# A change to a kernel

A Trainium2 kernel in raw Bass. Each change is traced through the code before it is run; then its result is given, and at the end why.

## The kernel

This version passes the check below. Parts that the changes do not touch are left out, as marked.

~~~python
import math
from contextlib import ExitStack
import concourse.bass as bass
from concourse import mybir
from concourse.alu_op_type import AluOpType as ALU
F32 = mybir.dt.float32
I32 = mybir.dt.int32
ACT = mybir.ActivationFunctionType
AX = mybir.AxisListType
P = 128
TILE = 128
GROUP = 2 * TILE
Q = 4
ITER = Q * GROUP
PAIR = 2 * GROUP
WIN = 32
NB = 5
S, V = 64, 32
D = S + 3 * V
EPS = 1e-5
INV_SQRT = lambda d: 1.0 / float(d) ** 0.5
class Layer:
    def __init__(self, vector_products, hidden, chunks):
        self.k = vector_products
        self.wn = 2 * S + V * self.k
        self.hidden = hidden
# ... lines 27 to 40 stand in the diff
    L0 = Layer(3, 64, [(S, P, slice(1, 4), 0), (S + P, P, slice(1, 4), 3), (S + 2 * P, 96, slice(0, 1), 6),
# ... lines 42 to 51 stand in the diff
        def sem(name):
            return ctx.enter_context(nc.semaphore(name))
        acc = sb("acc", [P, n_pad * U0])
        attr = sb("attr", [P, n_tiles, 4])
        rel = sb("rel", [P, n_pairs, 4])
        first = sb("first", [P, n_pairs], I32)
        flag = sb("flag", [P, 8], I32)
# ... lines 59 to 73 stand in the diff
        idx = sb("idx", [P, 2, 2 * Q], I32)
        prod = sb("prod", [P, Q, 2, L0.pn])
        rows = sb("rows", [P, Q, 2, D])
        hot = sb("hot", [P, 2, 4, WIN])
        whot = sb("whot", [P, 2, 4, WIN, 4])
        stage = sb("stage", [P, 2, U0 * P])
        xs = sb("xs", [S, NB, P])[:]
        xv = sb("xv", [96, NB, P])[:]
        xs_flat, xv_flat = (a.rearrange("p t n -> p (t n)") for a in (xs, xv))
# ... lines 83 to 90 stand in the diff
        tv = sb("tv", [96, NB, 2, P])[:]
        h_out = sb("h_out", [P, NB, D])[:]
        base = sb("base", [P, NB, D])[:]
        gates = sb("gates", [P, NB, 96])
        coef = sb("coef", [P, n_steps, 3, NB])
# ... lines 96 to 101 stand in the diff
        pre_ps = ps[:, 0:NB * 256].rearrange("p (t c) -> p t c", t=NB)
        turned = ps[:, 3 * 512:3 * 512 + NB * 3 * P].rearrange("p (t k c) -> p t k c", t=NB, k=3)
        LIN_BANKS = (7, 0, 1, 2, 7)
# ... lines 105 to 111 stand in the diff
        first_spread = sem("first_spread")
        setup_step = sem("setup_step")
        far_found = sem("far_found")
# ... lines 115 to 127 stand in the diff
        n1_lin, n1_lin_used, n1_stored = sem("n1_lin"), sem("n1_lin_used"), sem("n1_stored")
        n2_in, n2_staged, n2_tile, n2_scaled = sem("n2_in"), sem("n2_staged"), sem("n2_tile"), sem("n2_scaled")
        n2_summed, n2_out, n2_stored = sem("n2_summed"), sem("n2_out"), sem("n2_stored")
        var_ready = [sem("n1_var"), sem("n2_var")]
        std_ready = [sem("n1_std"), sem("n2_std")]
        chain = [sem("n1_chain"), sem("n2_chain")]
        passed = sem("passed")
        block = ctx.enter_context(nc.Block())
        def wait(eng, s, value):
            if not isinstance(value, int) or value > 0:
                eng.wait_ge(s, value)
        def hold(eng, s, value):
# ... lines 140 to 150 stand in the diff
            end = count - 1 if peel_last else count
            if end > first:
                with eng.Fori(first, end) as i:
                    body(i)
            if peel_last:
                body(count - 1)
        def spread(ap, axis, n):
            ap = ap.unsqueeze(axis)
# ... lines 159 to 201 stand in the diff
            (r1[96:128, R1S + 256:R1S + 384], comp[64:96, 0:128]),
            (r1[0:32, R1S + 384:R1S + 512], comp[64:96, 0:128]),
            (r1[0:64, R1W:R1W + 64], comp[0:64, 128:192]),
        ]
        for k in range(3):
# ... lines 207 to 213 stand in the diff
        first_f = setup[0:1, 3 * n_tiles:3 * n_tiles + n_pairs]
        o = 3 * n_tiles + n_pairs
        far_max = setup[:, o:o + 1]
        far_row = setup[0:1, o + 1:o + 2]
# ... lines 218 to 234 stand in the diff
            (r0[:, R0B:R0C].rearrange("p (k m c) -> p k m c", k=3, m=2)[:, :, 1], c0 * INV_SQRT(128)),
            (r0[:, R0C:R0D], c0 * INV_SQRT(128)), (r0[:, R0D:R0D + 96], c0 * INV_SQRT(96)),
# ... lines 237 to 243 stand in the diff
            ap = ap[bass.ds(j, 1)]
            return ap.rearrange("o p c -> (o p) c" if len(ap.shape) == 3 else "o p t c -> (o p) t c")
        def step_rows(dram):
            return dram.rearrange("(j t p) c -> j p t c", t=NB, p=P)
        def coef_of(table, j, m):
# ... lines 249 to 262 stand in the diff
            link(dve.tensor_reduce(stat[:, 0], z, AX.X, ALU.add))
            link(dve.tensor_scalar(stat[:, 1], stat[:, 0], 1.0 / D, None, ALU.mult))
            link(dve.tensor_tensor(z, z, spread(stat[:, 1], 2, D), ALU.subtract))
            link(dve.tensor_tensor(scratch, z, z, ALU.mult))
# ... lines 267 to 269 left out
        def deviation(act, l, j):
            act.wait_ge(var_ready[l], j + 1)
            act.activation(stat[:, 1], stat[:, 2], ACT.Sqrt, bias=eps[:], scale=1.0 / D).then_inc(std_ready[l], 1)
        class Link:
            def __init__(self, eng, s, start):
                self.eng, self.s, self.start, self.n = eng, s, start, 0
            def __call__(self, ins_):
                self.n += 1
                ins_.then_inc(self.s, 1)
                self.eng.wait_ge(self.s, self.start + self.n)
        class Edge:
            def __init__(self, n):
                self.loaded = sem(f"e{n}_loaded")
                self.mixed = sem(f"e{n}_mixed")
                self.hidden = sem(f"e{n}_hidden")
                self.weights = sem(f"e{n}_weights")
                self.index = [sem(f"e{n}_index{p}") for p in range(2)]
                self.rows = [sem(f"e{n}_rows{q}") for q in range(Q)]
                self.hot = sem(f"e{n}_hot")
                self.whot = sem(f"e{n}_whot")
                self.prod = sem(f"e{n}_prod")
# ... lines 291 to 295 left out
        def edge_loads(sp, l):
            e = edge[l]
            used = P if l == 0 else 10
            cols = ITER // 2 if l == 0 else ITER
            def nodes(i, par):
                sp.dma_start(idx[:, par], at(ins["src"], i)).then_inc(e.index[par], 16)
            def features(i):
                s = at(edge_feats[l], i)
                if l == 0:
                    sp.dma_start(edge_in[:, 0:512], s).then_inc(e.loaded, 16)
                else:
                    sp.dma_start(edge_in[0:10, 0:512], s[0]).then_inc(e.loaded, 16)
                    sp.dma_start(edge_in[32:42, 0:512], s[1]).then_inc(e.loaded, 16)
            def body(i, par):
                hold(sp, e.mixed, i)
                features(i)
                for q in range(Q):
                    hold(sp, e.rows[q], 32 * i)
                nodes(i + 1, par)
# ... lines 315 to 323 left out
        def edge_gathers(pool, l):
            e = edge[l]
            def body(i, par):
                hold(pool, e.index[par], 8 * i + 16 - 8 * par)
                for q in range(Q):
                    hold(pool, e.prod, i * Q + q - Q + 1)
                    for h in range(2):
                        pool.indirect_dma_start(
# ... lines 332 to 338 stand in the diff
            scale = INV_SQRT(64) if l == 0 else 1.0
            def body(i):
                act.wait_ge(e.mixed, i + 1)
                for q in range(Q):
                    wait(act, e.weights, (i - 1) * Q + q + 1)
                    act.activation(hidden[:, q * wide:(q + 1) * wide], hid_ps[:, q * wide:(q + 1) * wide], ACT.Silu,
                                   scale=scale).then_inc(e.hidden, 1)
# ... lines 346 to 349 left out
        def edge_tensor(pe, l, layer, general):
# ... lines 351 to 353 left out
            def mix(i):
                pe.wait_ge(e.loaded, loads * i + loads)
                wait(pe, e.hidden, Q * i)
                if l == 0:
                    pe.matmul(bank[0], w1_0[:], edge_in[:, 0:512], start=True, stop=True).then_inc(e.mixed, 1)
# ... lines 359 to 362 left out
            def radial(i, q):
                pe.wait_ge(e.hidden, i * Q + q + 1)
                wait(pe, e.prod, i * Q + q - 1)
                w = weights_of(q)
                for h in range(2):
                    if l == 0:
                        r = slice(64 * h, 64 * h + 64)
                        mm = pe.matmul(w[:, h, 0:layer.wn], hidden[r, q * P:(q + 1) * P], w2_0[r], start=True,
                                       stop=True)
                    else:
                        c = (2 * q + h) * P
                        mm = pe.matmul(w[:, h, 0:layer.wn], hidden[:, c:c + P], w2_1[:], start=True, stop=True)
                mm.then_inc(e.weights, 1)
            def sums(q, slot):
                o = bank[4 + slot][:, 0:WIN * layer.units].rearrange("p (n u) -> p n u", u=layer.units)
                for h in range(2):
                    t = 2 * (q % 2) + h
                    for m, (c, size, attrs, u) in enumerate(layer.chunks):
                        count = len(range(4)[attrs])
                        mm = pe.matmul(o[0:size, :, u:u + count], prod[:, q, h, c:c + size],
                                       whot[:, slot, t, :, attrs], start=(t == 0 and m == 0),
                                       stop=(t == 3 and m == len(layer.chunks) - 1), skip_group_check=True)
                mm.then_inc(e.agg, 1)
            def lagged(i, q):
# ... lines 387 to 390 left out
                if m % 2 == 0:
                    pe.wait_ge(e.whot, (i * Q + q - lag - m) // 2 + m // 2 + 1 if isinstance(i, int)
                               else i * 2 + (q - lag + 1) // 2 + 1)
                    w = (n // 2 - 1) if isinstance(i, int) else i * 2 + (q - lag) // 2 - 1
                    wait(pe, e.added, w)
                pe.wait_ge(e.prod, n + 1)
                sums(m, m // 2)
            def body(i, last=False):
                for q in range(Q):
                    radial(i, q)
                    if q == 1 and not last:
                        mix(i + 1)
                    if not general:
                        lagged(i, q)
                    elif q % 2 == 1:
                        w = i * 2 + q // 2
                        hold(pe, e.prod, i * Q + q + 1)
                        with pe.Fori(0, n_win) as v:
                            pe.wait_ge(e.whot, w * n_win + v + 1)
                            sums(q - 1, 0)
                            sums(q, 0)
# ... lines 412 to 418 left out
        def edge_vector(dve, l, layer, general):
            e = edge[l]
            U = layer.units
            def weighted_hot(w, slot, hot_slot, count, nodes):
# ... lines 423 to 425 left out
                dve.wait_ge(e.hot, count + 1)
                a = attr[:, 4 * w:4 * w + 4] if isinstance(w, int) else attr[:, bass.ds(w * 4, 4)]
                dve.tensor_tensor(whot[:, slot], spread(hot[:, hot_slot], 3, 4), spread(a, 2, WIN),
                                  ALU.mult).then_inc(e.whot, 1)
            def products(i, q):
                dve.wait_ge(e.rows[q], 32 * i + 32)
                dve.wait_ge(e.weights, i * Q + q + 1)
# ... lines 433 to 441 left out
                ins_.then_inc(e.prod, 1)
            def add(w, slot):
# ... lines 444 to 446 left out
                wait(dve, e.added, w)
                a = acc[:, bass.ds(offset, WIN * U)]
                dve.tensor_tensor(a, a, bank[4 + slot][:, 0:WIN * U], ALU.add).then_inc(e.added, 1)
            def body(i):
                for slot in range(2):
                    w = i * 2 + slot
                    if not general:
                        wait(dve, e.agg, i * Q + 2 * slot - 2)
                        weighted_hot(w, slot, slot, w, iota[:])
                        products(i, 2 * slot)
                        if not isinstance(i, int) or i > 0:
                            add(w - 2, slot)
                        products(i, 2 * slot + 1)
                        continue
                    products(i, 2 * slot)
                    products(i, 2 * slot + 1)
                    dve.tensor_copy(window[:], iota[:]).then_inc(e.window, 1)
                    hold(dve, e.window, w * (n_win + 1) + 1)
                    with dve.Fori(0, n_win) as v:
                        count = w * n_win + v
                        weighted_hot(w, 0, 0, count, window[:])
                        dve.wait_ge(e.agg, count * 2 + 2)
                        a = acc[:, bass.ds(v * (WIN * U), WIN * U)]
                        dve.tensor_tensor(a, a, bank[4][:, 0:WIN * U], ALU.add).then_inc(e.added, 1)
                        dve.wait_ge(e.added, count + 1)
                        dve.tensor_scalar(window[:], window[:], float(WIN), None, ALU.add).then_inc(e.window, 1)
                        dve.wait_ge(e.window, w * (n_win + 1) + v + 2)
            dve.memset(ps[:, 4 * 512:6 * 512], 0.0).then_inc(banks_cleared, 1)
            looped(dve, n_iter, body, first=2)
            if not general:
                for slot in range(2):
                    add(n_pairs - 2 + slot, slot)
                dve.wait_ge(e.added, n_pairs)
            dve.sem_inc(edges_done[l], 1)
# ... lines 481 to 508 stand in the diff
                sp.dma_start(xv_flat, at(ins["xv"], j)).then_inc(n1_in, 16)
            def load_rows1(j):
                sp.dma_start(x_rows, at(step_rows(ins["x_rows"]), j)).then_inc(n1_x_rows, 16)
            def store1(j):
                hold(sp, n1_lin_used, NB * j + NB)
                sp.dma_start(at(step_rows(h_dram[1]), j), h_out).then_inc(n1_stored, 16)
# ... lines 515 to 526 stand in the diff
            def load2(j):
                sp.dma_start(x_rows, at(step_rows(base_dram), j)).then_inc(n2_in, 16)
            def store2(j):
                hold(sp, n2_out, 2 * j + 2)
                sp.dma_start(at(step_rows(out), j), h_out).then_inc(n2_stored, 16)
            load2(0)
            with sp.Fori(1, n_steps) as j:
                hold(sp, n2_summed, j)
                load2(j)
                store2(j - 1)
            store2(n_steps - 1)
# ... lines 538 to 561 stand in the diff
            def turned_to_sbuf(j):
# ... lines 563 to 586 stand in the diff
            with eng.If(far_flag < 1):
                edges(eng, l, layer, False)
            with eng.Else():
                edges(eng, l, layer, True)
        @block.tensor
        def _(pe):
            pe.wait_ge(first_cast, 2)
            pe.matmul(first_bc, ones, first_f, start=True, stop=True).then_inc(first_spread, 1)
            pe.wait_ge(far_found, 1)
            pe.wait_ge(loaded, 16 * len(tables))
# ... lines 597 to 621 stand in the diff
                    pe.wait_ge(n1_staged, j * NB + t + 1)
                    pe.matmul(o[:, 0:96], xs[:, t], self0[0:S, 0:96], start=True, stop=False)
                    pe.matmul(o[:, 96:192], xv[:, t], self0[0:96, 96:192], start=False, stop=False,
                              skip_group_check=True)
                    for u in range(3):
                        pe.matmul(o[:, 96:192], unit(L0, t, u), r0[:, R0A + 96 * u:R0A + 96 * u + 96], start=False,
# ... lines 628 to 634 left out
                    pe.matmul(o[:, 0:96], unit(L0, t, 7)[0:S], r0[0:S, R0D:R0D + 96], start=False,
                              stop=True).then_inc(n1_tile, 1)
            def turn(j):
                pe.wait_ge(n1_x1, j + 1)
                for t in range(NB):
                    pe.transpose(turned[0:96, t, 1], zz_v[:, t, 0], ident[:])
                    pe.transpose(turned[0:96, t, 2], zz_v[:, t, 1], ident[:])
                    mm = pe.transpose(turned[:, t, 0], zz[:, t, 0:2 * S], ident[:])
                mm.then_inc(n1_turned, 1)
            def linears(j, scaled):
                pe.wait_ge(n1_copied, 2 * j + 2)
                for t in range(NB):
                    if t == 1:
                        pe.wait_ge(n1_scaled, scaled)
# ... lines 649 to 663 left out
                tile_sums(j, range(NB - 1, NB))
                linears(j - 1, j + 1)
            turn(n_steps - 1)
# ... lines 667 to 672 stand in the diff
                    pe.wait_ge(n2_staged, j * NB + t + 1)
                    o = bank[t][:, 0:2 * D].rearrange("p (m c) -> p m c", m=2)
                    for m, (u, k) in enumerate(((5, S), (0, P), (1, P), (4, 32))):
                        pe.matmul(o[:, :, 0:S], unit(L1, t, u)[0:k], r1[0:k, R1S + 128 * m:R1S + 128 * m + 128],
                                  start=(m == 0), stop=(m == 3))
                    pe.matmul(o[:, :, S:D], unit(L1, t, 3), r1[:, R1V:R1V + 192], start=True, stop=False)
                    for k in range(3):
                        mm = pe.matmul(o[:, :, S + V * k:S + V * k + V], unit(L1, t, k)[0:S], r1[0:S, R1W:R1W + 64],
                                       start=False, stop=(k == 2))
                    mm.then_inc(n2_tile, 1)
# ... lines 683 to 692 stand in the diff
            link(dve.tensor_copy(dst_f, dst_i))
            for m in range(2):
                dve.tensor_tensor(am[:, :, m], coef[:, :, m], coef[:, :, 2], ALU.mult)
            dve.wait_ge(first_spread, 1)
            link(dve.tensor_tensor(rel[:], dst_f.rearrange("p (w t) -> p w t", t=4), spread(first_bc, 2, 4),
# ... lines 698 to 703 left out
            link(dve.tensor_reduce(far_row, bank[6][0:1, 0:P], AX.X, ALU.max))
            link(dve.tensor_scalar(flag_f, far_row, (middle + 0.5) ** 2, None, ALU.is_gt))
            dve.tensor_copy(flag[0:1, 0:1], flag_f).then_inc(flag_ready, 1)
            dve.wait_ge(flag_spread, 1)
# ... lines 708 to 714 stand in the diff
            for tile, factor in signed:
# ... lines 716 to 735 stand in the diff
                dve.wait_ge(n1_tile, NB * j + NB)
                dve.tensor_tensor(pre, pre_ps[:, :, 0:192], spread(coef_of(coef, j, 0), 2, 192),
                                  ALU.mult).then_inc(n1_scaled, 1)
            def gated(j):
# ... lines 740 to 751 left out
                dve.tensor_tensor(zz_s, spread(z[:, :, 0:S], 2, 2), spread(ac, 3, S), ALU.mult)
                dve.tensor_tensor(zz_v, spread(z[:, :, S:D], 2, 2), spread(ac, 3, D - S), ALU.mult).then_inc(n1_x1, 1)
                assert link.n == LINKS1, link.n
            def collect(j):
                for t in range(NB):
                    dve.wait_ge(n1_lin, j * NB + t + 1)
# ... lines 758 to 763 stand in the diff
                scale(j)
                collect(j - 1)
                dve.wait_ge(n1_lin_used, NB * j)
# ... lines 767 to 773 stand in the diff
                dve.wait_ge(n2_tile, NB * j + NB)
                wait(dve, n2_out, 2 * j)
                o = ps[:, 0:NB * 512].rearrange("p (t c) -> p t c", t=NB)
                dve.tensor_tensor(z, o[:, :, 0:D], spread(coef_of(am, j, 0), 2, D), ALU.mult).then_inc(n2_scaled, 1)
                dve.tensor_tensor(scratch, o[:, :, D:2 * D], spread(coef_of(am, j, 1), 2, D),
                                  ALU.mult).then_inc(n2_scaled, 1)
# ... lines 780 to 785 left out
                wait(dve, n2_stored, 16 * j)
                dve.tensor_tensor(h_out[:, :, 0:S], z[:, :, 0:S], spread(stat[:, 0], 2, S),
                                  ALU.mult).then_inc(n2_out, 1)
                dve.tensor_tensor(h_out[:, :, S:D].rearrange("p t (c i) -> p t i c", i=3),
                                  z[:, :, S:D].rearrange("p t (i c) -> p t i c", i=3),
# ... lines 791 to 796 stand in the diff
    from concourse.bass_utils import run_bass_kernel_spmd
    x, src, dst = np.asarray(x), np.asarray(src), np.asarray(dst)
# ... lines 799 to 805 stand in the diff
        return np.pad(a, [(0, rows - a.shape[0])] + [(0, 0)] * (a.ndim - 1), **kw)
    def by_tile(a):
        return np.ascontiguousarray(np.moveaxis(a.reshape(-1, TILE, *a.shape[1:]), 0, 1))
    xp = pad(x, n_pad)
    x_rows = np.concatenate([xp[:, :S], xp[:, S:].reshape(n_pad, V, 3).transpose(0, 2, 1).reshape(n_pad, 3 * V)], 1)
    turned = x_rows.reshape(n_steps, NB * P, D).transpose(0, 2, 1)
    coef = np.concatenate([pad(a, n_pad) for a in (node_vec1, node_vec1_n2, node_vec1_n3)], 1)
    dst_p = pad(dst, e_pad, mode="edge")
    e64 = pad(edge_attr_64, e_pad).reshape(n_iter, Q, 2, TILE, 64)
    arrays = {
# ... lines 816 to 818 left out
        "src": pad(src, e_pad).reshape(n_iter, 2 * Q, TILE).transpose(0, 2, 1),
        "dst": by_tile(dst_p), "first": dst_p[::PAIR][None],
        "attr": by_tile(pad(edge_attr_4, e_pad)),
        "edge64": e64.transpose(0, 2, 4, 1, 3).reshape(n_iter, P, ITER // 2),
        "edge10": pad(edge_attr_10, e_pad).reshape(n_iter, 2, ITER // 2, 10).transpose(0, 1, 3, 2),
# ... lines 824 to 835 stand in the diff
           for k, a in arrays.items()}
    out = nc.dram_tensor("out", (n_pad, D), F32, kind="ExternalOutput").ap()
    gnn_kernel(nc, ins, out, n, e)
    r = run_bass_kernel_spmd(nc, [{f"in_{k}": a for k, a in arrays.items()}], core_ids=[0])
    return r.results[0]["out"][:n]
~~~

## The check

Each version is built for the chip and then run in the instruction-level simulator with its race detector on. The run must end, and the outputs must be finite and agree with the reference within bounds. A version can fail by a data race, a semaphore race, a deadlock, NaN or inf, wrong values, a read of memory that it has not written, or a refusal by the build. The simulator fills memory that was never written with NaN and refuses most reads of bytes that still belong to an earlier tile. The race detector takes semaphore waits and drains, with what follows from them, as order. Queue order serves between TensorE's matmuls and transposes, except in the row-tile case below; on another engine it does not order a compute instruction's write after an earlier compute instruction's read, whatever the distance. It also counts as data races, when nothing orders them, two engines on one PSUM bank and 32-partition quadrant, reads included; two matmuls from different row tiles of one tiling mode into one bank and quadrant; and two Pool instructions in which different Q7 cores both read or both write the same 16 partitions, the cores being counted from each operand's start partition. A wait on an engine's compute instruction covers its earlier compute instructions. Most reads of SBUF or PSUM bytes last written under another tensor's name are refused, padding included.

## Change 1, to the kernel above

~~~diff
--- before.py
+++ after.py
@@ -27,14 +27,41 @@
         self.pn = 2 * S + 3 * V * self.k
         self.chunks = chunks
         self.units = sum(len(range(4)[c[2]]) for c in chunks)
+R0A, R0B, R0C, R0D = 0, 3 * 96, 3 * 96 + 3 * 192, 4 * 96 + 3 * 192
+R0_COLS = R0D + 96
+R1S, R1V, R1W = 0, 4 * 128, 4 * 128 + 192
+R1_COLS = R1W + 64
+WEIGHTS = {
+    "lin0": 2 * 96,
+    "w1_0": P,
+    "w2_0": 2 * S + 3 * V,
+    "w1_1": P,
+    "w2_1": 2 * S + 2 * V,
+    "self0": 2 * 96,
+    "lin1s": 2 * S,
+    "lin1v": 4 * 96,
+    "r0": R0_COLS,
+    "l2t": 4 * 96,
+    "l3": 96,
+}
+def cross_parts():
+    parts = []
+    for k in range(3):
+        a, b = R0A + 96 * k, R0B + 192 * k + 96
+        for j, i, sign in (((k + 1) % 3, (k + 2) % 3, 1), ((k + 2) % 3, (k + 1) % 3, -1)):
+            row, col = ((64, a), (96, a), (0, b))[i]
+            parts.append((row, col + V * j, sign))
+    return parts
 def iterations(n_edges):
     return -(-n_edges // ITER) | 1
+def node_steps(n_nodes):
+    return -(-n_nodes // (NB * P)) | 1
 def gnn_kernel(nc, ins, out, n_nodes, n_edges):
     n_iter = iterations(n_edges)
     n_groups = n_iter * Q
     n_pairs = n_groups // 2
     n_tiles = 2 * n_groups
-    n_steps = -(-n_nodes // (NB * P))
+    n_steps = node_steps(n_nodes)
     n_pad = n_steps * NB * P
     n_win = -(-n_nodes // WIN)
     assert n_iter >= 4 and n_nodes + WIN - 1 <= n_pad
@@ -42,10 +69,6 @@
                        (0, S, slice(0, 1), 7)])
     L1 = Layer(2, 100, [(S, P, slice(1, 4), 0), (S + P, P, slice(0, 4, 3), 3), (0, S, slice(0, 1), 5)])
     U0, U1 = L0.units, L1.units
-    R0A, R0B, R0C, R0D = 0, 3 * 96, 3 * 96 + 3 * 192, 4 * 96 + 3 * 192
-    R0_COLS = R0D + 96
-    R1S, R1V, R1W = 0, 4 * 128, 4 * 128 + 192
-    R1_COLS = R1W + 64
     with ExitStack() as ctx:
         def sb(name, shape, dt=F32):
             return ctx.enter_context(nc.sbuf_tensor(name, shape, dt))
@@ -59,15 +82,15 @@
         iota = sb("iota", [P, WIN])
         window = sb("window", [P, WIN])
         ident = sb("ident", [P, P])
-        w1_0 = sb("w1_0", [P, P])
-        w2_0 = sb("w2_0", [P, L0.wn])
-        w1_1 = sb("w1_1", [P, P])
-        w2_1 = sb("w2_1", [P, L1.wn])
-        lin0 = sb("lin0", [P, 2 * 96])
-        self0 = sb("self0", [P, 2 * 96])
-        lin1s = sb("lin1s", [P, 2 * S])
-        lin1v = sb("lin1v", [P, 4 * 96])
-        r0 = sb("r0", [P, R0_COLS])
+        weights = sb("weights", [P, sum(WEIGHTS.values())])
+        w, o = {}, 0
+        for name, cols in WEIGHTS.items():
+            w[name] = weights[:, o:o + cols]
+            o += cols
+        lin0, w1_0, w2_0, w1_1, w2_1 = (w[name] for name in ("lin0", "w1_0", "w2_0", "w1_1", "w2_1"))
+        self0, lin1s, lin1v, r0 = (w[name] for name in ("self0", "lin1s", "lin1v", "r0"))
+        l2t, l3 = w["l2t"][0:96], w["l3"][0:96]
+        front = WEIGHTS["lin0"]
         r1 = sb("r1", [P, R1_COLS])
         edge_in = sb("edge_in", [P, ITER])
         hidden = sb("hidden", [P, ITER])
@@ -83,8 +106,9 @@
         x_rows = sb("x_rows", [P, NB, D])[:]
         pre = sb("pre", [P, NB, 192])[:]
         scratch = pre[:, :, 0:D]
-        z = sb("z", [P, NB, D])[:]
-        zz = sb("zz", [P, NB, 2 * D])[:]
+        z_all = sb("z", [P, NB * D])[:]
+        z = z_all.rearrange("p (t c) -> p t c", t=NB)
+        zz = prod[:].rearrange("p q h c -> p (q h c)")[:, 0:NB * 2 * D].rearrange("p (t c) -> p t c", t=NB)
         zz_s = zz[:, :, 0:2 * S].rearrange("p t (m c) -> p t m c", m=2)
         zz_v = zz[:, :, 2 * S:2 * D].rearrange("p t (m c) -> p t m c", m=2)
         ts = sb("ts", [P, NB, P])[:]
@@ -96,6 +120,7 @@
         am = sb("am", [P, n_steps, 2, NB])
         stat = sb("stat", [P, 3, NB])
         eps = sb("eps", [P, 1])
+        zero = sb("zero", [P, 1])
         ps = ctx.enter_context(nc.psum_tensor("ps", [P, 8 * 512], F32))
         bank = [ps[:, 512 * b:512 * b + 512] for b in range(8)]
         hid_ps = ps[:, 0:2 * 512]
@@ -105,7 +130,8 @@
         h_dram = [nc.dram_tensor(f"h{l}_rows", [n_pad, D], F32).ap() for l in range(2)]
         base_dram = nc.dram_tensor("base_rows", [n_pad, D], F32).ap()
         loaded = sem("loaded")
-        cleared = sem("cleared")
+        front_landed = sem("front_landed")
+        front_scaled = sem("front_scaled")
         weights_landed = sem("weights_landed")
         weights_scaled = sem("weights_scaled")
         first_cast = sem("first_cast")
@@ -115,13 +141,15 @@
         far_turned = sem("far_turned")
         flag_ready = sem("flag_ready")
         flag_spread = sem("flag_spread")
+        r1_cleared = sem("r1_cleared")
         comp_ready = sem("comp_ready")
         comp_scaled = sem("comp_scaled")
         comp_placed = sem("comp_placed")
         acc_zeroed = sem("acc_zeroed")
         banks_cleared = sem("banks_cleared")
         edges_done = [sem(f"edges_done{l}") for l in range(2)]
-        n0_in, n0_mm, n0_out, n0_stored = sem("n0_in"), sem("n0_mm"), sem("n0_out"), sem("n0_stored")
+        n0_in = [sem(f"n0_in{p}") for p in range(2)]
+        n0_mm, n0_out, n0_stored = sem("n0_mm"), sem("n0_out"), sem("n0_stored")
         n1_in, n1_x_rows, n1_staged, n1_tile = sem("n1_in"), sem("n1_x_rows"), sem("n1_staged"), sem("n1_tile")
         n1_scaled, n1_gates, n1_x1 = sem("n1_scaled"), sem("n1_gates"), sem("n1_x1")
         n1_turned, n1_copied = sem("n1_turned"), sem("n1_copied")
@@ -140,11 +168,12 @@
             if not isinstance(value, int) or value > 0:
                 eng.wait_ge(s, value)
                 eng.sem_inc(passed, 1)
-        def looped2(eng, body):
+        def looped2(eng, count, body):
             body(0, 0)
-            with eng.Fori(1, n_iter - 1, 2) as i:
-                body(i, 1)
-                body(i + 1, 0)
+            if count > 1:
+                with eng.Fori(1, count - 1, 2) as i:
+                    body(i, 1)
+                    body(i + 1, 0)
         def looped(eng, count, body, first=1, peel_last=False):
             for i in range(first):
                 body(i)
@@ -159,43 +188,8 @@
             shape = list(ap.shape)
             shape[axis] = n
             return ap.to_broadcast(shape)
-        fc1, fc2 = ins["L0_gnn_fc_w1"], ins["L0_gnn_fc_w2"]
-        placed = [(w1_0[0:64, 0:64], fc1), (w1_0[64:128, 64:128], fc1)]
-        for o, a, b in ((0, 0, 128), (128, 192, 224), (160, 160, 192), (192, 128, 160)):
-            placed += [(w2_0[p:p + 64, o:o + b - a], fc2[:, a:b]) for p in (0, 64)]
-        for o, a, b in ((0, 0, 128), (128, 160, 192), (160, 128, 160)):
-            placed.append((w2_1[0:100, o:o + b - a], ins["L1_gnn_W_fc2"][:, a:b]))
-        placed += [(w1_1[p:p + 10, 0:100], ins["L1_gnn_W_fc1"]) for p in (0, 32)]
-        lin2s, lin2v = ins["L0_gnn_lin2_ws"], ins["L0_gnn_lin2_wv"]
-        placed += [
-            (lin0[0:S, 0:S], ins["L0_gnn_lin1_ws"]), (self0[0:S, 0:96], ins["L0_gnn_sc_ws"]),
-            (r0[0:S, R0D:R0D + 96], lin2s[0:64]),
-        ]
-        for i in range(3):
-            placed += [
-                (lin0[V * i:V * i + V, 96 + V * i:96 + V * i + V], ins["L0_gnn_lin1_wv"]),
-                (self0[V * i:V * i + V, 96 + V * i:96 + V * i + V], ins["L0_gnn_sc_wv"]),
-            ]
-        for m, part in enumerate(("l1_a", "sc_a", "l1_c", "sc_c")):
-            r, c = S * (m // 2), S * (m % 2)
-            placed.append((lin1s[r:r + S, c:c + S], ins[f"L1_gnn_Ws_{part}"]))
-            for i in range(3):
-                placed.append((lin1v[V * i:V * i + V, m * 96 + V * i:m * 96 + V * i + V], ins[f"L1_gnn_Wv_{part}"]))
-        signs = []
-        for k in range(3):
-            a, b = R0A + 96 * k, R0B + 192 * k
-            placed.append((r0[0:64, a + V * k:a + V * k + V], lin2v[0:64]))
-            placed.append((r0[V + V * k:2 * V + V * k, b:b + 96], lin2s[64:96]))
-            placed.append((r0[V * k:V * k + V, R0C + V * k:R0C + V * k + V], lin2v[64:96]))
-            for j, i, sign in (((k + 1) % 3, (k + 2) % 3, 1), ((k + 2) % 3, (k + 1) % 3, -1)):
-                r, col = ((64, a), (96, a), (0, b + 96))[i]
-                part = r0[r:r + V, col + V * j:col + V * j + V]
-                placed.append((part, lin2v[96:128]))
-                signs.append((part, sign))
-        l2t, l3, comp = acc[0:96, 0:4 * 96], acc[0:96, 384:384 + 96], acc[0:96, 512:512 + 192]
-        for m, part in enumerate(("Ws_l2_a_t", "Ws_l2_c_t", "Wv_l2_a_t", "Wv_l2_c_t")):
-            placed.append((l2t[:, 96 * m:96 * m + 96], ins[part]))
-        placed += [(l3[:, 0:S], ins["L1_gnn_Ws_l3"]), (l3[:, S:96], ins["L1_gnn_Wv_l3"])]
+        signed = [(r0[r:r + V, c:c + V], sign * INV_SQRT(2)) for r, c, sign in cross_parts()]
+        comp = z_all[0:96, 0:192]
         comp_parts = [
             (r1[0:64, R1S:R1S + 128], comp[0:64, 0:128]),
             (r1[64:96, R1S + 128:R1S + 256], comp[64:96, 0:128]),
@@ -207,7 +201,7 @@
             for m in range(2):
                 col = R1V + 96 * m + V * k
                 comp_parts.append((r1[V + V * k:2 * V + V * k, col:col + V], comp[64:96, 128 + V * m:128 + V * m + V]))
-        setup = acc[:, 1024:]
+        setup = prod[:].rearrange("p q h c -> p (q h c)")
         dst_i = setup[:, 0:n_tiles].bitcast(I32)
         dst_f = setup[:, n_tiles:2 * n_tiles]
         far = setup[:, 2 * n_tiles:3 * n_tiles]
@@ -218,17 +212,14 @@
         flag_f = setup[0:1, o + 2:o + 3]
         flag_all = setup[:, o + 3:o + 4]
         ones = setup[0:1, o + 4:o + 4 + P]
-        SCRATCH = 1024 + o + 4 + P
-        assert n_pairs <= 512 and SCRATCH <= n_pad * U1
+        assert n_pairs <= 512 and o + 4 + P <= Q * 2 * L0.pn
         first_bc = bank[7][:, 0:n_pairs]
         tables = [(dst_i, ins["dst"]), (first[0:1, :], ins["first"]), (iota[:], ins["iota"]),
                   (ident[:], ins["ident"]), (attr[:], ins["attr"]), (coef[:], ins["coef"])]
-        clears = [w1_0[:], w1_1[:], w2_1[:], lin0[:], self0[:], lin1v[:], r0[:], r1[:]]
         c0 = INV_SQRT(64) * INV_SQRT(16)
         c1 = INV_SQRT(16)
         C_S, C_X = math.sin(math.pi / 8.0), math.cos(math.pi / 8.0)
         scaled = [
-            (lin0[0:S, 0:S], INV_SQRT(S)), (lin0[0:96, 96:192], INV_SQRT(V)),
             (self0[0:S, 0:96], INV_SQRT(S)), (self0[0:96, 96:192], INV_SQRT(V)),
             (r0[:, 0:R0B], c0 * INV_SQRT(128)),
             (r0[:, R0B:R0C].rearrange("p (k m c) -> p k m c", k=3, m=2)[:, :, 0], c0 * INV_SQRT(96) * INV_SQRT(3)),
@@ -237,7 +228,6 @@
             (lin1s[:, S:2 * S], C_S), (lin1v[0:96, 96:192], C_S),
             (lin1v[0:96, 288:384], C_S),
         ]
-        signed = [(part, sign * INV_SQRT(2)) for part, sign in signs]
         def at(ap, j):
             if isinstance(j, int):
                 return ap[j]
@@ -249,14 +239,19 @@
             if isinstance(j, int):
                 return table[:, j, m]
             return table[:, bass.ds(j, 1)].rearrange("p o m t -> p (o m) t")[:, m]
-        def stage_tiles(act, layer, staged, used, j, tiles=range(NB)):
+        x_slots = [(xs_flat, xv_flat), (ts[0:S].rearrange("p t n -> p (t n)"),
+                                        tv.rearrange("p t m n -> p (t m n)")[:, 0:NB * P])]
+        def stage_tiles(pool, layer, staged, used, j, clear):
             U = layer.units
-            for t in tiles:
+            for t in range(NB):
                 c = j * NB + t
-                wait(act, used, c if t == 0 else c - 1)
+                hold(pool, used, c if t == 0 else c - 1)
                 s = acc[:, c * (U * P):(c + 1) * (U * P)] if isinstance(c, int) else \
                     acc[:, bass.ds(c * (U * P), U * P)]
-                act.activation(stage[:, t % 2, 0:U * P], s, ACT.Copy).then_inc(staged, 1)
+                pool.tensor_copy(stage[:, t % 2, 0:U * P], s).then_inc(staged, 1)
+                if clear:
+                    hold(pool, staged, c + 1)
+                    pool.tensor_copy(s, zero[:].to_broadcast([P, U * P])).then_inc(acc_zeroed, 1)
         def unit(layer, t, u):
             return stage[:, t % 2, 0:layer.units * P].rearrange("p (n u) -> p n u", u=layer.units)[:, :, u]
         def norm(dve, l, j, link):
@@ -332,7 +327,7 @@
                             out=rows[:, q, h], out_offset=None, in_=h_dram[l],
                             in_offset=bass.IndirectOffsetOnAxis(ap=idx[:, par, 2 * q + h:2 * q + h + 1], axis=0),
                         ).then_inc(e.rows[q], 16)
-            looped2(pool, body)
+            looped2(pool, n_iter, body)
         def edge_silu(act, l):
             e = edge[l]
             wide = P if l == 0 else GROUP
@@ -481,28 +476,28 @@
         LINKS1, LINKS2 = 9, 6
         @block.sync
         def _(sp):
-            for tile, s in tables:
+            for tile, s in tables[:3]:
                 sp.dma_start(tile, s).then_inc(loaded, 16)
-            sp.wait_ge(cleared, len(clears))
-            for tile, s in placed:
-                sp.dma_start(tile, s).then_inc(weights_landed, 16)
-            def load0(j):
-                sp.dma_start(xs_flat, at(ins["xs"], j)).then_inc(n0_in, 16)
-                sp.dma_start(xv_flat, at(ins["xv"], j)).then_inc(n0_in, 16)
+            sp.dma_start(weights[:, 0:front], ins["weights"][:, 0:front]).then_inc(front_landed, 16)
+            for tile, name in zip(x_slots[0], ("xs", "xv")):
+                sp.dma_start(tile, ins[name][0]).then_inc(n0_in[0], 16)
+            for tile, s in tables[3:]:
+                sp.dma_start(tile, s).then_inc(loaded, 16)
+            sp.dma_start(weights[:, front:], ins["weights"][:, front:]).then_inc(weights_landed, 16)
+            def load0(j, par):
+                for tile, name in zip(x_slots[par], ("xs", "xv")):
+                    sp.dma_start(tile, at(ins[name], j)).then_inc(n0_in[par], 16)
             def store0(j):
                 hold(sp, n0_out, j + 1)
                 sp.dma_start(at(step_rows(h_dram[0]), j), h_out).then_inc(n0_stored, 16)
-            def rows0(j):
-                hold(sp, n0_mm, j)
-                load0(j)
-                store0(j - 1)
-            load0(0)
-            with sp.Fori(1, n_steps) as j:
-                rows0(j)
+            def rows0(j, par):
+                hold(sp, n0_mm, j + 1)
+                load0(j + 2, par)
+                store0(j)
+            load0(1, 1)
+            looped2(sp, n_steps - 2, rows0)
+            store0(n_steps - 2)
             store0(n_steps - 1)
-            sp.wait_ge(comp_scaled, 3)
-            for tile, s in comp_parts:
-                sp.dma_start(tile, s).then_inc(comp_placed, 16)
             edge_loads(sp, 0)
             def load1(j):
                 sp.dma_start(xs_flat, at(ins["xs"], j)).then_inc(n1_in, 16)
@@ -515,12 +510,17 @@
                 sp.dma_start(at(step_rows(base_dram), j), base).then_inc(n1_stored, 16)
             load1(0)
             load_rows1(0)
-            with sp.Fori(1, n_steps) as j:
-                hold(sp, n1_tile, NB * j)
-                load1(j)
-                hold(sp, n1_x1, j)
-                load_rows1(j)
+            hold(sp, n1_tile, NB)
+            load1(1)
+            hold(sp, n1_x1, 1)
+            load_rows1(1)
+            with sp.Fori(1, n_steps - 1) as j:
+                hold(sp, n1_tile, NB * j + NB)
+                load1(j + 1)
                 store1(j - 1)
+                hold(sp, n1_x1, j + 1)
+                load_rows1(j + 1)
+            store1(n_steps - 2)
             store1(n_steps - 1)
             edge_loads(sp, 1)
             sp.wait_ge(n1_stored, 32 * n_steps)
@@ -538,24 +538,24 @@
             sp.wait_ge(n2_stored, 16 * n_steps)
         @block.gpsimd
         def _(pool):
-            pool.memset(acc[:, SCRATCH:], 0.0).then_inc(acc_zeroed, 1)
+            pool.memset(zero[:], 0.0).then_inc(acc_zeroed, 1)
+            pool.memset(acc[:], 0.0).then_inc(acc_zeroed, 1)
             pool.wait_ge(n0_stored, 16 * n_steps)
             edge_gathers(pool, 0)
-            cols = n_pad * U1
-            a = 0
-            for t in range(n_steps):
-                b = min((t + 1) * NB * P * U0, cols)
-                pool.wait_ge(n1_staged, NB * (t + 1))
-                if a < b:
-                    pool.memset(acc[:, a:b], 0.0).then_inc(acc_zeroed, 1)
-                a = max(a, b)
+            pool.wait_ge(edges_done[0], 1)
+            pool.wait_ge(acc_zeroed, 2)
+            looped(pool, n_steps, lambda j: stage_tiles(pool, L0, n1_staged, n1_tile, j, True))
             pool.wait_ge(n1_stored, 32 * n_steps)
             edge_gathers(pool, 1)
-        zero_parts = len([t for t in range(n_steps) if t * NB * P * U0 < n_pad * U1])
+            pool.wait_ge(edges_done[1], 1)
+            looped(pool, n_steps, lambda j: stage_tiles(pool, L1, n2_staged, n2_tile, j, False))
         @block.scalar
         def _(act):
+            act.wait_ge(r1_cleared, 1)
+            act.wait_ge(comp_scaled, 3)
+            for tile, s in comp_parts:
+                act.dma_start(tile, s).then_inc(comp_placed, 16)
             edge_silu(act, 0)
-            act.wait_ge(edges_done[0], 1)
             def gate(j):
                 act.wait_ge(n1_scaled, j + 1)
                 act.activation(gates[:], pre[:, :, 0:96], ACT.Sigmoid).then_inc(n1_gates, 1)
@@ -563,24 +563,15 @@
                 act.wait_ge(n1_turned, j + 1)
                 act.activation(ts, turned[:, :, 0], ACT.Copy).then_inc(n1_copied, 1)
                 act.activation(tv, turned[0:96, :, 1:3], ACT.Copy).then_inc(n1_copied, 1)
-            stage_tiles(act, L0, n1_staged, n1_tile, 0)
             gate(0)
             with act.Fori(1, n_steps) as j:
-                stage_tiles(act, L0, n1_staged, n1_tile, j, range(2))
                 deviation(act, 0, j - 1)
-                stage_tiles(act, L0, n1_staged, n1_tile, j, range(2, NB))
                 turned_to_sbuf(j - 1)
                 gate(j)
             deviation(act, 0, n_steps - 1)
             turned_to_sbuf(n_steps - 1)
             edge_silu(act, 1)
-            act.wait_ge(edges_done[1], 1)
-            stage_tiles(act, L1, n2_staged, n2_tile, 0)
-            with act.Fori(1, n_steps) as j:
-                stage_tiles(act, L1, n2_staged, n2_tile, j, range(2))
-                deviation(act, 1, j - 1)
-                stage_tiles(act, L1, n2_staged, n2_tile, j, range(2, NB))
-            deviation(act, 1, n_steps - 1)
+            looped(act, n_steps, lambda j: deviation(act, 1, j))
         def branched(eng, edges, l, layer):
             eng.wait_ge(flag_ready, 1)
             far_flag = eng.value_load(flag[0:1, 0:1], min_val=0, max_val=1)
@@ -597,25 +588,26 @@
             pe.matmul(bank[6][0:1, 0:P], far_max, ident[:], start=True, stop=True).then_inc(far_turned, 1)
             pe.wait_ge(flag_ready, 1)
             pe.matmul(bank[5][:, 0:1], ones, flag_f, start=True, stop=True).then_inc(flag_spread, 1)
-            pe.wait_ge(weights_landed, 16 * len(placed))
-            for m in range(4):
-                a, b = ((0, S), (0, S), (S, 96), (S, 96))[m]
-                c = (0, 64, 128, 160)[m]
-                mm = pe.matmul(bank[4][0:96, c:c + b - a], l2t[:, 96 * m:96 * m + 96], l3[:, a:b], start=True,
+            pe.wait_ge(front_scaled, 2)
+            def rows0(j, par):
+                pe.wait_ge(n0_in[par], 16 * j + 32 - 16 * par)
+                wait(pe, n0_out, j)
+                s, v = (a.rearrange("p (t n) -> p t n", t=NB) for a in x_slots[par])
+                for t in range(NB):
+                    pe.matmul(pre_ps[:, t, 0:S], s[:, t], lin0[0:S, 0:S], start=True, stop=True)
+                    mm = pe.matmul(pre_ps[:, t, S:D], v[:, t], lin0[0:96, 96:192], start=True, stop=True)
+                mm.then_inc(n0_mm, 1)
+            looped2(pe, n_steps, rows0)
+            pe.wait_ge(weights_landed, 16)
+            for m, (a, b, c) in enumerate(((0, S, 0), (0, S, 64), (S, 96, 128), (S, 96, 160))):
+                mm = pe.matmul(bank[7][0:96, c:c + b - a], l2t[:, 96 * m:96 * m + 96], l3[:, a:b], start=True,
                                stop=True)
             mm.then_inc(comp_ready, 1)
-            pe.wait_ge(weights_scaled, len(scaled) + len(signed))
-            def rows0(j):
-                pe.wait_ge(n0_in, 32 * j + 32)
-                wait(pe, n0_out, j)
-                for t in range(NB):
-                    pe.matmul(pre_ps[:, t, 0:S], xs[:, t], lin0[0:S, 0:S], start=True, stop=True)
-                    mm = pe.matmul(pre_ps[:, t, S:D], xv[:, t], lin0[0:96, 96:192], start=True, stop=True)
-                mm.then_inc(n0_mm, 1)
-            looped(pe, n_steps, rows0)
             pe.wait_ge(n0_out, n_steps)
+            pe.wait_ge(comp_scaled, 3)
             branched(pe, edge_tensor, 0, L0)
             pe.wait_ge(edges_done[0], 1)
+            pe.wait_ge(weights_scaled, len(scaled) + len(signed))
             def tile_sums(j, tiles):
                 for t in tiles:
                     o = pre_ps[:, t]
@@ -667,6 +659,7 @@
             linears(n_steps - 1, n_steps)
             branched(pe, edge_tensor, 1, L1)
             pe.wait_ge(edges_done[1], 1)
+            pe.wait_ge(comp_placed, 16 * len(comp_parts))
             def rows2(j):
                 wait(pe, n2_scaled, 2 * j)
                 for t in range(NB):
@@ -683,10 +676,13 @@
             looped(pe, n_steps, rows2)
         @block.vector
         def _(dve):
-            for tile in clears:
-                dve.memset(tile, 0.0).then_inc(cleared, 1)
+            dve.memset(r1[:], 0.0).then_inc(r1_cleared, 1)
             dve.memset(eps[:], EPS).then_inc(setup_step, 1)
             dve.memset(ones, 1.0).then_inc(first_cast, 1)
+            dve.wait_ge(front_landed, 16)
+            dve.tensor_scalar(lin0[0:S, 0:S], lin0[0:S, 0:S], INV_SQRT(S), None, ALU.mult).then_inc(front_scaled, 1)
+            dve.tensor_scalar(lin0[0:96, 96:192], lin0[0:96, 96:192], INV_SQRT(V), None,
+                              ALU.mult).then_inc(front_scaled, 1)
             dve.wait_ge(loaded, 16 * len(tables))
             link = Link(dve, setup_step, 1)
             dve.tensor_copy(first_f, first[0:1, :]).then_inc(first_cast, 1)
@@ -708,7 +704,13 @@
             link(dve.tensor_copy(flag_all, bank[5][:, 0:1]))
             link(dve.scalar_tensor_tensor(out=rel[:], in0=spread(first_bc, 2, 4), scalar=flag_all,
                                           in1=rel[:], op0=ALU.mult, op1=ALU.add))
-            dve.wait_ge(weights_landed, 16 * len(placed))
+            def rows0(j):
+                dve.wait_ge(n0_mm, j + 1)
+                wait(dve, n0_stored, 16 * j)
+                dve.tensor_tensor(h_out, pre_ps[:, :, 0:D], spread(coef_of(coef, j, 0), 2, D),
+                                  ALU.mult).then_inc(n0_out, 1)
+            looped(dve, n_steps, rows0)
+            dve.wait_ge(weights_landed, 16)
             for tile, factor in scaled:
                 dve.tensor_scalar(tile, tile, factor, None, ALU.mult).then_inc(weights_scaled, 1)
             dve.wait_ge(weights_scaled, len(scaled))
@@ -716,20 +718,11 @@
                 dve.tensor_scalar(tile, tile, factor, None, ALU.mult).then_inc(weights_scaled, 1)
             dve.wait_ge(comp_ready, 1)
             g = c1 * C_X
-            dve.tensor_scalar(comp[0:64, :], bank[4][0:64, 0:192], g, None, ALU.mult).then_inc(comp_scaled, 1)
-            dve.tensor_scalar(comp[64:96, 0:128], bank[4][64:96, 0:128], g * INV_SQRT(3), None,
+            dve.tensor_scalar(comp[0:64, :], bank[7][0:64, 0:192], g, None, ALU.mult).then_inc(comp_scaled, 1)
+            dve.tensor_scalar(comp[64:96, 0:128], bank[7][64:96, 0:128], g * INV_SQRT(3), None,
                               ALU.mult).then_inc(comp_scaled, 1)
-            dve.tensor_scalar(comp[64:96, 128:192], bank[4][64:96, 128:192], g, None,
+            dve.tensor_scalar(comp[64:96, 128:192], bank[7][64:96, 128:192], g, None,
                               ALU.mult).then_inc(comp_scaled, 1)
-            def rows0(j):
-                dve.wait_ge(n0_mm, j + 1)
-                wait(dve, n0_stored, 16 * j)
-                dve.tensor_tensor(h_out, pre_ps[:, :, 0:D], spread(coef_of(coef, j, 0), 2, D),
-                                  ALU.mult).then_inc(n0_out, 1)
-            looped(dve, n_steps, rows0)
-            dve.wait_ge(n0_stored, 16 * n_steps)
-            dve.wait_ge(comp_placed, 16 * len(comp_parts))
-            dve.memset(acc[:, 0:SCRATCH], 0.0).then_inc(acc_zeroed, 1)
             dve.wait_ge(acc_zeroed, 2)
             branched(dve, edge_vector, 0, L0)
             def scale(j):
@@ -758,6 +751,7 @@
                     o = bank[LIN_BANKS[t]]
                     dve.tensor_copy(h_out[:, t], o[:, 0:D])
                     dve.tensor_tensor(base[:, t], o[:, D:2 * D], z[:, t], ALU.add).then_inc(n1_lin_used, 1)
+            dve.wait_ge(comp_placed, 16 * len(comp_parts))
             scale(0)
             gated(0)
             with dve.Fori(1, n_steps) as j:
@@ -767,7 +761,7 @@
                 gated(j)
                 dve.wait_ge(n1_stored, 32 * j)
             collect(n_steps - 1)
-            dve.wait_ge(acc_zeroed, 2 + zero_parts)
+            dve.wait_ge(acc_zeroed, 2 + NB * n_steps)
             branched(dve, edge_vector, 1, L1)
             def rows2(j):
                 link = Link(dve, chain[1], j * LINKS2)
@@ -791,6 +785,42 @@
                                   spread(spread(stat[:, 0], 2, 3), 3, V), ALU.mult).then_inc(n2_out, 1)
                 assert link.n == LINKS2, link.n
             looped(dve, n_steps, rows2)
+def placed_weights(given):
+    import numpy as np
+    tiles = {name: np.zeros((P, cols), np.float32) for name, cols in WEIGHTS.items()}
+    def put(name, row, col, block):
+        tiles[name][row:row + block.shape[0], col:col + block.shape[1]] = block
+    g0 = {name[len("L0_gnn_"):]: np.asarray(a) for name, a in given.items() if name.startswith("L0_gnn_")}
+    g1 = {name[len("L1_gnn_"):]: np.asarray(a) for name, a in given.items() if name.startswith("L1_gnn_")}
+    for h in range(2):
+        put("w1_0", S * h, S * h, g0["fc_w1"])
+        put("w1_1", 32 * h, 0, g1["W_fc1"])
+        for col, a, b in ((0, 0, 128), (128, 192, 224), (160, 160, 192), (192, 128, 160)):
+            put("w2_0", S * h, col, g0["fc_w2"][:, a:b])
+    for col, a, b in ((0, 0, 128), (128, 160, 192), (160, 128, 160)):
+        put("w2_1", 0, col, g1["W_fc2"][:, a:b])
+    put("lin0", 0, 0, g0["lin1_ws"])
+    put("self0", 0, 0, g0["sc_ws"])
+    for i in range(3):
+        put("lin0", V * i, 96 + V * i, g0["lin1_wv"])
+        put("self0", V * i, 96 + V * i, g0["sc_wv"])
+    for m, part in enumerate(("l1_a", "sc_a", "l1_c", "sc_c")):
+        put("lin1s", S * (m // 2), S * (m % 2), g1[f"Ws_{part}"])
+        for i in range(3):
+            put("lin1v", V * i, 96 * m + V * i, g1[f"Wv_{part}"])
+    lin2s, lin2v = g0["lin2_ws"], g0["lin2_wv"]
+    put("r0", 0, R0D, lin2s[0:64])
+    for k in range(3):
+        put("r0", 0, R0A + 96 * k + V * k, lin2v[0:64])
+        put("r0", V + V * k, R0B + 192 * k, lin2s[64:96])
+        put("r0", V * k, R0C + V * k, lin2v[64:96])
+    for row, col, _ in cross_parts():
+        put("r0", row, col, lin2v[96:128])
+    for m, part in enumerate(("Ws_l2_a", "Ws_l2_c", "Wv_l2_a", "Wv_l2_c")):
+        put("l2t", 0, 96 * m, g1[part].T)
+    put("l3", 0, 0, g1["Ws_l3"])
+    put("l3", 0, S, g1["Wv_l3"])
+    return np.concatenate(list(tiles.values()), 1)
 def kernel(x, src, dst, edge_attr_10, edge_attr_4, edge_attr_64, node_vec1, node_vec1_n2, node_vec1_n3, **weights):
     import numpy as np
     import concourse.bacc as bacc
@@ -799,7 +829,7 @@
     n, e = x.shape[0], src.shape[0]
     n_iter = iterations(e)
     e_pad = n_iter * ITER
-    n_steps = -(-n // (NB * P))
+    n_steps = node_steps(n)
     n_pad = n_steps * NB * P
     def pad(a, rows, **kw):
         a = np.asarray(a)
@@ -824,12 +854,7 @@
         "iota": np.tile(np.arange(WIN, dtype=np.float32), (P, 1)),
         "ident": np.eye(P, dtype=np.float32),
     }
-    for name, w in weights.items():
-        w = np.asarray(w)
-        if name[-6:] in ("s_l2_a", "s_l2_c", "v_l2_a", "v_l2_c"):
-            arrays[name[-7:] + "_t"] = w.T
-        else:
-            arrays[name] = w
+    arrays["weights"] = placed_weights(weights)
     nc = bacc.Bacc("TRN2", target_bir_lowering=False, num_devices=1)
     arrays = {k: np.ascontiguousarray(a) for k, a in arrays.items()}
     ins = {k: nc.dram_tensor(f"in_{k}", a.shape, mybir.dt.from_np(a.dtype), kind="ExternalInput").ap()
~~~

### Trace

Step 1. The diff in order.
- Constants, `WEIGHTS`, `cross_parts` and `node_steps` (forced odd) move to module level.
- Nine weight tensors plus `l2t` and `l3` become slices of one `weights` tile; `r1` stays separate.
- `zz` becomes a view of `prod`, `comp` a view of `z_all`, `setup` a view of `prod`; `zero` is new.
- Semaphores: `cleared` goes; `front_landed`, `front_scaled`, `r1_cleared` are new; `n0_in` becomes a pair.
- `looped2` takes a count. The weight DMAs of `placed` go. `x_slots` adds `ts`/`tv` as a second slot.
- `stage_tiles` moves from ScalarE to Pool and clears `acc` for layer 0.
- SP: new DMA order, a two-deep `rows0`, and layer-1 loads one step further ahead.
- ScalarE issues the `comp_parts` DMAs and loses staging.
- PE: `rows0` comes first, then comp in bank 7; waits move.
- DVE: one clear (`r1`), `lin0` scaled early, `rows0` before the other scalings; the `n0_stored` wait, the early `comp_placed` wait and the `acc` memset go.
- Host: `placed_weights`.

Step 2. Weight layout. Host and kernel both walk `WEIGHTS` in the same order, and `lin0` is first, so `front` = 192 columns. The total is 192+128+224+128+192+192+128+384+1056+384+96 = 3104 columns. Do the blocks land where they did? `w2_0` keeps columns 0, 128, 160 and 192 with the same sources at rows 0 and 64. For the signed parts, the old `b + 96` is now inside `b`, so the result is the same. `l2t` receives `g1[part].T`, as the old `w.T` did. Rows that the old code memset arrive as host zeros. The placement matches.

Step 3. Who scales what, and who reads when? `lin0` is scaled in two disjoint blocks after `front_landed` 16; PE waits `front_scaled` 2. The edge weights `w1_*` and `w2_*` are not in `scaled`, so PE's `weights_landed` 16 covers them. `self0`, `r0`, `lin1s` and `lin1v` are read only after `weights_scaled, len(scaled) + len(signed)`. The signed pass rewrites parts of `r0` after `wait_ge(weights_scaled, len(scaled))`.

Step 4. `rows0` with n_steps = 5.
- SP loads step 0 into slot 0 and step 1 into slot 1. `looped2(sp, 3, rows0)` runs j = 0, 1, 2, loads steps 2, 3, 4 and stores 0, 1, 2; the tail stores 3 and 4.
- PE waits `16 * j + 32 - 16 * par`: 32, 32, 64, 64, 96. Each slot receives 32 per load on its own semaphore, so the values fit.
- Slot reuse: the load of j+2 follows `n0_mm` ≥ j+1, so step j has been read and its wait has passed.
- `h_out`: DVE waits `n0_stored` 16j before rewriting it.
- Odd n_steps makes both counts odd, so the pairs in `Fori(1, count - 1, 2)` come out even. n_steps = 1 would break `load0(1, 1)`. The node count is not printed, so nothing can be concluded from that.

Step 5. Removed `dve.wait_ge(n0_stored, 16 * n_steps)`. Can `collect(0)` overwrite `h_out` during the last `store0`? Pool waits `n0_stored, 16 * n_steps` before the gathers, and `products` waits `e.rows[q]`, which those gathers raise. DVE is therefore ordered after the store through Pool.

Step 6. `setup` in `prod`. `ones` and `first_f` are read by PE before `first_spread`, `far_max` before `far_turned`, and `flag_f` before `flag_spread`; DVE waits on `first_spread` and `flag_spread` in printed lines. The part around `far_turned` is left out, but `flag_spread` comes later on PE and covers it. Only then does `products` write `prod`. Size: 26·n_iter + 132 ≤ 3328 holds up to n_iter 122; the edge count is not printed.

Step 7. `zz` in `prod`. `gated(0)` writes it after DVE has waited for the layer-0 adds, which follow PE's sums. Layer-1 `products` waits `e.weights`, raised by PE after `turn(n_steps - 1)` and `linears`. `zz` takes 5·320 = 1600 of 3328 columns. No overlap in time.

Step 8. `comp` in `z_all`, and bank 7. PE writes bank 7 after `rows0`, in which it waited `n0_out` ≥ n_steps−1; DVE's last `first_bc` read precedes those increments. DVE reads bank 7 after `comp_ready`, and PE enters the edges only after `comp_scaled` 3. ScalarE copies into `r1` after `r1_cleared` and `comp_scaled`. DVE writes `z` only after `comp_placed`, waited before `scale(0)`; PE waits it before `rows2` reads `r1`. Could ScalarE block the edges? It waits `comp_scaled`, which needs PE's comp matmuls, DVE and SP, none of which waits on ScalarE first.

Step 9. Pool staging.
- Tile c goes to slot t % 2. With NB = 5, tile c = 5 (t = 0) reuses the slot of tile 4 and holds for `n1_tile` ≥ 5. At t = 2, c = 7 it reuses tile 5's slot and needs ≥ 6 = c−1. Both are right.
- Clearing: the copy reads `acc`, then `hold(pool, staged, c + 1)`, then the zero write. Queue order alone would not order a write after a read; this wait does.
- `zero` was written by Pool, and `wait_ge(acc_zeroed, 2)` precedes its first read. All operands are SBUF and start at partition 0, so each Q7 core keeps its own partitions, as the Trainium skill's GPSIMD page assigns them.
- Increments: 2 + 5·n_steps, exactly DVE's `2 + NB * n_steps`. The cleared span is n_steps·5·1024 = n_pad·8 columns, all of `acc`.
- Layer-1 staging follows `edges_done[1]`, behind which PE's last layer-0 stage reads lie.

Step 10. SP in layer 1, n_steps = 3. It loads 0, holds `n1_tile` 5, loads 1, holds `n1_x1` 1, loads rows 1. At j = 1 it holds `n1_tile` 10, loads 2, does store 0 (`n1_lin_used` 5), holds `n1_x1` 2, loads rows 2. Does anything wait in a circle? PE's tile 10 needs load 1, staging, `n1_x1` 1 and `n1_scaled` 1, but no store. DVE runs `scale(1)`, `collect(0)`, `gated(1)` and only then waits `n1_stored` 32. `gated(1)` has rows 1 and raises `n1_x1` to 2. `scale(2)` needs load 2, already issued. Stores 1 and 2 follow the loop. No cycle.

Step 11. ScalarE without staging. `gate(j)` rewrites `gates` after `n1_scaled` j+1, which DVE raises after `gated(j-1)`. `turned_to_sbuf(j)` rewrites `ts` after `n1_turned` j+1, and `linears(j-1)` precedes that turn on PE. In layer 2 the loop only runs `deviation`, paced by `var_ready`.

Step 12. Space. Dropping `zz` saves 6400 bytes and `l2t`/`l3` add 1920. An even step count would add 640·8·4 = 20480 bytes of `acc`. Fixed tiles come to roughly 87 KB; five steps add 102 KB, near 190 KB plus edge tables, below the roughly 208 KiB usable. The node count is not printed, so the total cannot be formed exactly.

Step 13. No printed line leaves an access unordered. The riskiest new access is Pool's zeroing of `acc` right after reading it, closed by `hold(pool, staged, c + 1)`; next is the `h_out` rewrite without its direct wait, closed through the gathers. What remains open is the unprinted sizes and the builder's handling of Pool copies at register offsets. The forecast is a pass.

Verdict before the run: it passes the check (chance of passing: 80 in 100).

### Result

The version passed the check.

## Why change 1 passed

A near version failed with a data race:

~~~text
RaceCondition: Single-core race (core 0)
WRITE(z) without proper synchronization with prior op READ(z) that updates comp_placed to 64, but this WRITE only waited on comp_placed >= 0. The prior op is SDMA packets on HWDGE queue of Activation (qActDynamicHW) engines 0,1,2,3,4,5,6,7,8,9,10,11,12,13,14,15 (#3 on engine 0).
Prior Instruction I-802 : ACT DMACopy out=[dt.float32@r1_set+384:[[768, 32], [1, 128]]] in=[dt.float32@z_set+51200:[[800, 32], [1, 128]]] queue=qActDynamicHW mode=Copy oob_is_err=True cce_op=AluOpType.bypass single_packet=False ant_dge_precooked=False  update:S[comp_placed]+=16
[cut]
~~~

From that version to this one:

~~~diff
--- before.py
+++ after.py
@@ -752,4 +752,5 @@
                     dve.tensor_copy(h_out[:, t], o[:, 0:D])
                     dve.tensor_tensor(base[:, t], o[:, D:2 * D], z[:, t], ALU.add).then_inc(n1_lin_used, 1)
+            dve.wait_ge(comp_placed, 16 * len(comp_parts))
             scale(0)
             gated(0)
~~~

The weak spot is the new home of `comp`. It is now `z_all[0:96, 0:192]`, a view of the tensor that layer 1 uses as `z`, and ScalarE's queue copies it into `r1` by DMA through `comp_parts`. In the earlier kernel `comp` lay in `acc`, and DVE waited for `comp_placed` before its memset there.

Here `dve.wait_ge(comp_placed, 16 * len(comp_parts))` stands before `scale(0)`. With 11 parts it waits for 176, so every copy has finished reading `comp` before layer 1 starts to rewrite `z`.

The near version lacks only that line, and its run failed. The message names a write of `z` that had waited on `comp_placed >= 0`, against the read by I-802, which raises the semaphore to 64. I-802 is the fourth copy, `(r1[0:32, R1S + 384:R1S + 512], comp[64:96, 0:128])`: offset 51200 is row 64 times 800 columns. The write is likely the first one to `z` in `gated(0)`, whose lines are left out.

PE's `comp_placed` wait before `rows2` comes after layer 1's node phase and cannot hold DVE there. The deciding rule is in the message and the skill's DMA page: DMA data counts as moved only at the full semaphore count.

The trace in hindsight. Step 8 decided it: it names the `comp_placed` wait before `scale(0)` as what keeps `z` safe. One phrase there is false: "DVE writes `z` only after `comp_placed`". The three `comp` scalings write `z_all` earlier; the copies read their results and are ordered behind them by `act.wait_ge(comp_scaled, 3)`.

Step 13 ranked Pool's clearing of `acc` and the `h_out` rewrite as riskiest and did not list this wait. Step 11's order of `linears(j-1)` before the turn rests partly on left-out lines. The fixed-tile figure in step 12 is an estimate.

The pass settles the doubts about unprinted sizes and about Pool copies at register offsets for build and simulator; it settles nothing about the chip.

To carry over. When a temporary that DMAs read is moved into a tensor used again later, check that the engine rewriting that tensor is ordered after the full completion count of all those DMAs before its first write, by its own wait or through an engine that waited for it.
